# A change to a kernel

A Trainium2 kernel in Tile. Each change is traced through the code before it is run; then its result is given, and at the end why.

## The reference

~~~python
import numpy as np
import jax
import jax.numpy as jnp
def _softmax(x, axis=-1):
    return jax.nn.softmax(x, axis=axis)
def _gelu(x):
    return jax.nn.gelu(x, approximate=True)
def _silu(x):
    return jax.nn.silu(x)
def _sigmoid(x):
    return jax.nn.sigmoid(x)
def _layernorm(x, axis=-1, eps=1e-05):
    m = jnp.mean(x, axis=axis, keepdims=True)
    v = jnp.var(x, axis=axis, keepdims=True)
    return (x - m) / jnp.sqrt(v + eps)
def _scatter_add(tgt, idx, src, axis=0):
    return tgt.at[idx].add(src)
def _segment_sum(src, seg, n):
    return jax.ops.segment_sum(src, seg, n)
kernel_name = 'mk_seq_preln_d1_jaxref_r4_ae8c2d'
def setup_inputs(seed: int=0):
    np.random.seed(seed)
    _w = jnp.asarray
    def _L0_attn_setup():
        import jax, jax.numpy as jnp
        import numpy as np
        B, N, DIM, H = (2, 512, 256, 16)
        DH = DIM // H
        SCALE = DH ** (-0.5)
        def _rotary_emb(n, d, dtype):
            inv_freq = 1.0 / 10000.0 ** (jnp.arange(0, d, 2, dtype=jnp.float32) / d)
            freqs = jnp.outer(jnp.arange(n, dtype=jnp.float32), inv_freq)
            return jnp.concatenate([freqs, freqs], axis=-1).astype(dtype)
        def _rotate_half(x):
            x1, x2 = jnp.split(x, 2, axis=-1)
            return jnp.concatenate([-x2, x1], axis=-1)
        def _apply_rotary(freqs, t):
            return t * jnp.cos(freqs) + _rotate_half(t) * jnp.sin(freqs)
        key = jax.random.key(seed)
        ks = jax.random.split(key, 4)
        x = jax.random.normal(ks[0], (B, N, DIM), dtype=jnp.float32)
        Wq = jax.random.normal(ks[1], (DIM, DIM), dtype=jnp.float32) * DIM ** (-0.5)
        Wkv = jax.random.normal(ks[2], (DIM, DIM), dtype=jnp.float32) * DIM ** (-0.5)
        Wout = jax.random.normal(ks[3], (DIM, DIM), dtype=jnp.float32) * DIM ** (-0.5)
        bout = jnp.zeros((DIM,), dtype=jnp.float32)
        return {'x': x, 'Wq': Wq, 'Wkv': Wkv, 'Wout': Wout, 'bout': bout}
    _L0_attn_in = _L0_attn_setup()
    def _L0_ffn_setup():
        import jax, jax.numpy as jnp
        import numpy as np
        B, S, D = (4, 1024, 256)
        DD = 4 * D
        N_EXPERTS = 8
        CAPACITY = 1.0
        LN_EPS = 1e-05
        key = jax.random.key(seed)
        ks = jax.random.split(key, 8)
        s1 = 1.0 / np.sqrt(D)
        s2 = 1.0 / np.sqrt(DD)
        return {'x': jax.random.normal(ks[0], (B, S, D), jnp.float32), 'gate_w': jax.random.normal(ks[1], (N_EXPERTS, D), jnp.float32) * 0.02, 'ln_w': jnp.ones((D,), jnp.float32), 'ln_b': jnp.zeros((D,), jnp.float32), 'fc1s': jax.random.normal(ks[2], (N_EXPERTS, DD, D), jnp.float32) * s1, 'b1s': jax.random.normal(ks[3], (N_EXPERTS, DD), jnp.float32) * s1, 'fc2s': jax.random.normal(ks[4], (N_EXPERTS, D, DD), jnp.float32) * s2, 'b2s': jax.random.normal(ks[5], (N_EXPERTS, D), jnp.float32) * s2}
    _L0_ffn_in = _L0_ffn_setup()
    _d = {'L0_attn_x': _L0_attn_in['x'], 'L0_attn_Wq': _L0_attn_in['Wq'], 'L0_attn_Wkv': _L0_attn_in['Wkv'], 'L0_attn_Wout': _L0_attn_in['Wout'], 'L0_attn_bout': _L0_attn_in['bout'], 'L0_ffn_gate_w': _L0_ffn_in['gate_w'], 'L0_ffn_ln_w': _L0_ffn_in['ln_w'], 'L0_ffn_ln_b': _L0_ffn_in['ln_b'], 'L0_ffn_fc1s': _L0_ffn_in['fc1s'], 'L0_ffn_b1s': _L0_ffn_in['b1s'], 'L0_ffn_fc2s': _L0_ffn_in['fc2s'], 'L0_ffn_b2s': _L0_ffn_in['b2s']}
    _x0 = _d['L0_attn_x']
    _d['L0_attn_x'] = jax.random.normal(jax.random.fold_in(jax.random.key(seed), 1), (8, 1024, 256), dtype=_x0.dtype)
    del _x0
    return _d
def reference(L0_attn_x, L0_attn_Wq, L0_attn_Wkv, L0_attn_Wout, L0_attn_bout, L0_ffn_gate_w, L0_ffn_ln_w, L0_ffn_ln_b, L0_ffn_fc1s, L0_ffn_b1s, L0_ffn_fc2s, L0_ffn_b2s):
    def _L0_attn_ref(x, Wq, Wkv, Wout, bout):
        import jax, jax.numpy as jnp
        import numpy as np
        B, N, DIM, H = (2, 512, 256, 16)
        DH = DIM // H
        SCALE = DH ** (-0.5)
        def _rotary_emb(n, d, dtype):
            inv_freq = 1.0 / 10000.0 ** (jnp.arange(0, d, 2, dtype=jnp.float32) / d)
            freqs = jnp.outer(jnp.arange(n, dtype=jnp.float32), inv_freq)
            return jnp.concatenate([freqs, freqs], axis=-1).astype(dtype)
        def _rotate_half(x):
            x1, x2 = jnp.split(x, 2, axis=-1)
            return jnp.concatenate([-x2, x1], axis=-1)
        def _apply_rotary(freqs, t):
            return t * jnp.cos(freqs) + _rotate_half(t) * jnp.sin(freqs)
        b, n, dim = x.shape
        q = x @ Wq
        kv = x @ Wkv
        split = lambda t: t.reshape(b, n, H, DH).transpose(0, 2, 1, 3).reshape(b * H, n, DH)
        q, kv = (split(q), split(kv))
        freqs = _rotary_emb(n, DH, x.dtype)[None]
        q = _apply_rotary(freqs, q)
        kv = _apply_rotary(freqs, kv)
        q = q * SCALE
        att = jnp.einsum('bmd,bnd->bmn', q, kv)
        attn = jax.nn.softmax(att, axis=-1)
        out = jnp.einsum('bij,bjd->bid', attn, kv)
        out = out.reshape(b, H, n, DH).transpose(0, 2, 1, 3).reshape(b, n, dim)
        return out @ Wout + bout
    def _L0_ffn_ref(x, gate_w, ln_w, ln_b, fc1s, b1s, fc2s, b2s):
        import jax, jax.numpy as jnp
        import numpy as np
        B, S, D = (4, 1024, 256)
        DD = 4 * D
        N_EXPERTS = 8
        CAPACITY = 1.0
        LN_EPS = 1e-05
        og_shape = x.shape
        d = og_shape[-1]
        xf = x.reshape(-1, d)
        bs = xf.shape[0]
        n = gate_w.shape[0]
        k = int(bs * CAPACITY) // n
        scores = jax.nn.softmax(xf @ gate_w.T, axis=-1)
        vals, idx = jax.lax.top_k(scores.T, k)
        kept_w = vals.T
        kept_idx = idx.T
        flat_idx = kept_idx.reshape(-1)
        y = xf[flat_idx].reshape(k, n, d)
        mu = y.mean(-1, keepdims=True)
        var = ((y - mu) ** 2).mean(-1, keepdims=True)
        y = (y - mu) * jax.lax.rsqrt(var + LN_EPS) * ln_w + ln_b
        h = jnp.einsum('knd,nfd->knf', y, fc1s) + b1s
        h = jax.nn.gelu(h, approximate=True)
        out = jnp.einsum('knf,ndf->knd', h, fc2s) + b2s
        out = out * kept_w[..., None]
        xf = xf.at[flat_idx].add(out.reshape(k * n, d))
        return xf.reshape(og_shape)
    x = L0_attn_x
    x = x + _L0_attn_ref(_layernorm(x, axis=-1), L0_attn_Wq, L0_attn_Wkv, L0_attn_Wout, L0_attn_bout)
    x = x + _L0_ffn_ref(_layernorm(x, axis=-1), L0_ffn_gate_w, L0_ffn_ln_w, L0_ffn_ln_b, L0_ffn_fc1s, L0_ffn_b1s, L0_ffn_fc2s, L0_ffn_b2s)
    return x
_drawn_inputs = setup_inputs
def setup_inputs(seed=0):
    import zlib
    import numpy as np
    out = dict(_drawn_inputs(seed))
    spreads = {'L0_attn_bout': (0.0, 0.1), 'L0_ffn_ln_w': (1.0, 0.6), 'L0_ffn_ln_b': (0.0, 0.8)}
    factors = {'L0_ffn_b1s': 8.0, 'L0_ffn_b2s': 8.0}
    for name, (base, spread) in spreads.items():
        noise = np.random.default_rng([zlib.crc32(name.encode()), seed]).standard_normal(out[name].shape)
        drawn = base * np.exp(spread * noise) if base else spread * noise
        out[name] = jnp.asarray(drawn.astype(out[name].dtype))
    for name, factor in factors.items():
        out[name] = (out[name] * factor).astype(out[name].dtype)
    return out
~~~

## The kernel

This version passes the check below.

~~~python
from contextlib import ExitStack
import concourse.bass as bass
import concourse.tile as tile
from concourse import mybir
from concourse.masks import make_identity
from concourse._compat import with_exitstack
F32 = mybir.dt.float32
F32R = mybir.dt.float32r
BF16 = mybir.dt.bfloat16
I32 = mybir.dt.int32
AF = mybir.ActivationFunctionType
ALU = mybir.AluOpType
AX = mybir.AxisListType
PSUM = bass.MemoryType.PSUM
DRAM = bass.MemoryType.DRAM
P = 128
H = 16
DH = 16
HS = 32
EPS = 1e-5
@with_exitstack
def preln_attention_moe_kernel(
    ctx: ExitStack,
    tc: tile.TileContext,
    x: bass.AP,
    wq: bass.AP,
    wkv: bass.AP,
    wout: bass.AP,
    bout: bass.AP,
    gate_t: bass.AP,
    ln_w: bass.AP,
    ln_b: bass.AP,
    fc1_t: bass.AP,
    b1_t: bass.AP,
    fc2_t: bass.AP,
    b2: bass.AP,
    cos_t: bass.AP,
    sin_t: bass.AP,
    out: bass.AP,
):
    nc = tc.nc
    B, N, D = x.shape
    E = gate_t.shape[1]
    FF = fc1_t.shape[2]
    T = N // P
    DC = D // P
    FC = FF // P
    NT = B * T
    K = B * N // E
    KT = K // P
    ROW = D + E
    NG = H // 4
    QW = 512
    assert DC == 2 and T == 8 and N == 2 * QW and K % (4 * P) == 0 and KT <= 8
    const = ctx.enter_context(tc.tile_pool(name="const", bufs=1))
    dram = ctx.enter_context(tc.tile_pool(name="scratch", bufs=1, space=DRAM))
    rows_d = dram.tile([B * N, ROW], F32, name="rows_d")
    out_rows = out.rearrange("b n d -> (b n) d")
    ident = const.tile([P, P], F32, name="ident")
    make_identity(nc, ident)
    mhalf = const.tile([P, T], F32, name="mhalf")
    nc.gpsimd.memset(mhalf, -0.5)
    scores = const.tile([P, E, NT], F32, name="scores")
    with ExitStack() as actx:
        wts = actx.enter_context(tc.tile_pool(name="wts", bufs=1))
        side = actx.enter_context(tc.tile_pool(name="side", bufs=2))
        one = actx.enter_context(tc.tile_pool(name="one", bufs=1))
        kq = actx.enter_context(tc.tile_pool(name="kq", bufs=3))
        prob = actx.enter_context(tc.tile_pool(name="prob", bufs=6))
        small = actx.enter_context(tc.tile_pool(name="small", bufs=2))
        ps_e = actx.enter_context(tc.tile_pool(name="ps_e", bufs=2, space=PSUM))
        ps_m = actx.enter_context(tc.tile_pool(name="ps_m", bufs=4, space=PSUM))
        actx.enter_context(tc.manual_schedule())
        T2 = T // 2
        LEAD = 15
        xt_first = side.tile([P, T2, D], F32, tag="x", name="x_0_0")
        nc.sync.dma_start(xt_first, x[0, 0:QW, :].rearrange("(t p) d -> p t d", p=P))
        wqkv = wts.tile([P, DC, 2, D], F32, name="wqkv")
        nc.scalar.dma_start(wqkv[:, :, 0, :], wq.rearrange("(c p) d -> p c d", p=P))
        nc.scalar.dma_start(wqkv[:, :, 1, :], wkv.rearrange("(c p) d -> p c d", p=P))
        cos = wts.tile([P, T, DH // 2], F32, name="cos")
        nc.sync.dma_start(cos, cos_t.rearrange("(t p) d -> p t d", p=P))
        sin = wts.tile([P, T, 2, DH // 2], F32, name="sin")
        nc.sync.dma_start(
            sin.rearrange("p t a d -> p t (a d)"), sin_t.rearrange("(t p) d -> p t d", p=P)
        )
        wo = wts.tile([P, DC, D], F32, name="wo")
        gate = wts.tile([P, DC, HS], F32, name="gate")
        bo = wts.tile([P, D], F32, name="bo")
        VS = DH + 1
        v_bufs = []
        for i in range(2):
            t_ = wts.tile([P, T, H * VS + HS - VS], F32, name=f"v{i}")
            (nc.vector if i == 0 else nc.gpsimd).memset(t_, 1.0)
            v_bufs.append(t_)
        blank = prob.tile([P, 2, QW], F32, tag="e", name="blank")
        nc.vector.memset(blank, 0.0)
        top_bufs = []
        for i in range(2):
            t_ = wts.tile([P, 2, QW], F32R, name=f"top{i}")
            nc.vector.tensor_copy(t_, blank)
            top_bufs.append(t_)
        ones_f = wts.tile([P, P], F32, name="ones_f")
        nc.vector.memset(ones_f, 1.0)
        ones_r = wts.tile([P, P], F32R, name="ones_r")
        nc.vector.tensor_copy(ones_r, ones_f)
        def load_late_weights():
            nc.sync.dma_start(wo, wout.rearrange("(c p) d -> p c d", p=P))
            nc.gpsimd.memset(gate, 0.0)
            nc.sync.dma_start(gate[:, :, 0:E], gate_t.rearrange("(c p) e -> p c e", p=P))
            nc.sync.dma_start(bo, bout.to_broadcast([P, D]))
        halves, outs, grp = {}, {}, {}
        class Task:
            def __init__(self, gen, after=None, batch=None):
                self.gen, self.after, self.batch = gen, after, batch
                self.ready, self.kind = -(10**6), "s"
            def advance(self, now):
                got = next(self.gen, None)
                if got is None:
                    self.kind = None
                    if self.after is not None:
                        self.after()
                elif isinstance(got, tuple):
                    self.ready, self.kind = got[0], "s"
                elif isinstance(got, int):
                    self.ready, self.kind = now + got, "s"
                else:
                    self.kind = got
        def row_stats(src, tag):
            mv = small.tile([P, T2, 2], F32, tag=f"mv_{tag}", name=f"mv_{tag}")
            for t in range(T2):
                if t % 2 == 0:
                    yield "s"
                st = small.tile([P, nc.vector.BN_STATS_DIM], F32, tag="bnst", name="bnst", bufs=4)
                nc.vector.bn_stats(st, src[:, t, :])
                nc.vector.bn_aggr(mv[:, t, :], st)
            ve = small.tile([P, T2], F32, tag=f"ve_{tag}", name=f"ve_{tag}")
            nc.gpsimd.tensor_scalar(ve, mv[:, :, 1], EPS, None, ALU.add)
            rstd = small.tile([P, T2], F32, tag=f"rs_{tag}", name=f"rs_{tag}")
            nc.gpsimd.tensor_tensor(rstd, ve, mhalf[:, 0:T2], ALU.pow)
            return mv, rstd
        def again(stats):
            mv, rstd = stats
            var = small.tile([P, T2], F32, tag="ve_c", name="ve_c")
            nc.gpsimd.tensor_tensor(var, rstd, rstd, ALU.mult)
            nc.gpsimd.tensor_tensor(var, var, mv[:, :, 1], ALU.mult)
            nc.gpsimd.tensor_scalar(var, var, EPS, None, ALU.add)
            rstd2 = small.tile([P, T2], F32, tag="rs_c", name="rs_c")
            nc.gpsimd.tensor_tensor(rstd2, var, mhalf[:, 0:T2], ALU.pow)
            return rstd2
        def scaled(eng, dst, src, stats):
            mv, rstd = stats
            for t in range(T2):
                eng.tensor_scalar(
                    dst[:, t, :], src[:, t, :], mv[:, t, 0:1], rstd[:, t : t + 1],
                    ALU.subtract, ALU.mult,
                )
        def transposed(src):
            pt = ps_m.tile([P, QW], F32, tag="m", name="ps_t")
            for t in range(T2):
                nc.tensor.transpose(pt[:, t * P : (t + 1) * P], src(t), ident)
            return pt
        def rotate(b, t, pp, qk):
            hd = DH // 2
            first = b == 0
            eng = nc.vector if first else nc.gpsimd
            if first:
                pe = side.tile([P, 2 * D], F32, tag="pe", name="pe")
                raw = pp
            else:
                pe = side.tile([P, 2 * D], F32, tag="pe", name="pe")
                nc.scalar.copy(pe, pp)
                raw = pe
            v4 = raw.rearrange("p (h a d) -> p h a d", a=2, d=hd)
            u = side.tile([P, 2 * H, DH], F32, tag="u", name="u")
            for a in range(2):
                s3 = sin[:, t, a, :].unsqueeze(1).to_broadcast([P, 2 * H, hd])
                eng.tensor_tensor(u[:, :, a * hd : (a + 1) * hd], v4[:, :, 1 - a, :], s3, ALU.mult)
            c4 = cos[:, t, :].unsqueeze(1).unsqueeze(1).to_broadcast([P, 2 * H, 2, hd])
            eng.tensor_tensor(pe.rearrange("p (h a d) -> p h a d", a=2, d=hd), v4, c4, ALU.mult)
            nc.gpsimd.tensor_tensor(
                qk.rearrange("p a d -> p (a d)"), pe, u.rearrange("p h d -> p (h d)"), ALU.add
            )
            kd = v_bufs[b % 2][:, t, 0 : H * VS].rearrange("p (h d) -> p h d", d=VS)[:, :, 0:DH]
            nc.gpsimd.tensor_copy(kd, qk[:, 1, :].rearrange("p (h d) -> p h d", d=DH))
        def write_halves(d, rows, cols, hi, lo, keys):
            for part, src_t in enumerate((hi, lo)):
                pair = slice(part, None, 2) if keys else slice(2 * part, 2 * part + 2)
                nc.sync.dma_start(
                    d[rows, pair, cols], src_t.bitcast(F32).unsqueeze(1).to_broadcast([P, 2, QW])
                )
        def split_halves(b, hf, c, s, pt):
            q_d, k_d, _ = halves[b]
            first = b == 0 and c == 0
            hi = side.tile([P, QW], F32R, tag="hi", name="hi")
            lo = side.tile([P, QW], F32R, tag="lo", name="lo")
            full = None
            if first:
                nc.scalar.copy(hi, pt)
                nc.vector.tensor_tensor(lo, pt, hi.bitcast(F32), ALU.subtract)
            if not first or s == 1:
                full = side.tile([P, QW], F32, tag="full", name="full")
                nc.scalar.copy(full, pt)
            if not first:
                nc.gpsimd.tensor_copy(hi, full)
                nc.gpsimd.tensor_tensor(lo, full, hi.bitcast(F32), ALU.subtract)
            rows = slice(c * P, (c + 1) * P)
            if s == 0:
                write_halves(q_d[hf], rows, slice(0, QW), hi, lo, False)
            else:
                write_halves(k_d, rows, slice(hf * QW, (hf + 1) * QW), hi, lo, True)
            return full
        def split_steps(b, hf, c, full):
            dif = side.tile([P, QW], F32, tag="u", name="dif")
            nc.gpsimd.tensor_copy(dif[:, 0:P], full[:, 0:P])
            nc.gpsimd.tensor_tensor(dif[:, P:QW], full[:, P:QW], full[:, 0 : QW - P], ALU.subtract)
            hi = side.tile([P, QW], F32R, tag="hi", name="dhi")
            lo = side.tile([P, QW], F32R, tag="lo", name="dlo")
            nc.gpsimd.tensor_copy(hi, dif)
            nc.gpsimd.tensor_tensor(lo, dif, hi.bitcast(F32), ALU.subtract)
            write_halves(
                halves[b][2], slice(c * P, (c + 1) * P), slice(hf * QW, (hf + 1) * QW), hi, lo, True
            )
        def load_x(b, hf):
            xt = side.tile([P, T2, D], F32, tag="x", name=f"x_{b}_{hf}")
            nc.sync.dma_start(
                xt, x[b, hf * QW : (hf + 1) * QW, :].rearrange("(t p) d -> p t d", p=P)
            )
            return xt
        def prologue(b):
            q_d = dram.tile([2, D, 4, QW], F32, tag="q_d", name=f"q_d{b}", bufs=2)
            k_d = dram.tile([D, 4, N], F32, tag="k_d", name=f"k_d{b}", bufs=2)
            s_d = dram.tile([D, 4, N], F32, tag="s_d", name=f"s_d{b}", bufs=2)
            halves[b] = (q_d, k_d, s_d)
            if b == 0:
                xts = [xt_first, load_x(b, 1)]
            else:
                xts = [load_x(b, hf) for hf in range(2)]
                yield 6
            qks = []
            def normalised(hf):
                stats = yield from row_stats(xts[hf], "a")
                scaled(nc.vector if b == 0 else nc.gpsimd, xts[hf], xts[hf], stats)
            yield from normalised(0)
            yield 3
            for hf in range(2):
                yield "x"
                xnT = one.tile([P, DC, QW], F32, tag="T", name=f"xnT_{b}_{hf}")
                for c in range(DC):
                    pt = transposed(lambda t: xts[hf][:, t, c * P : (c + 1) * P])
                    nc.scalar.copy(xnT[:, c, :], pt)
                qk = side.tile([P, T2, 2, D], F32, tag="qk", name=f"qk_{b}_{hf}")
                qks.append(qk)
                if hf == 0:
                    yield (2 * T * NG * (b - 1) + 1,)
                other = normalised(1) if hf == 0 else None
                for j in range(T2):
                    if other is not None:
                        kind = next(other, None)
                        if kind is not None:
                            yield kind
                    yield "x"
                    pp = ps_m.tile([P, QW], F32, tag="m", name="ps_p")
                    for c in range(DC):
                        nc.tensor.matmul(
                            pp,
                            lhsT=xnT[:, c, j * P : (j + 1) * P],
                            rhs=wqkv[:, c].rearrange("p a d -> p (a d)"),
                            start=(c == 0),
                            stop=(c == DC - 1),
                        )
                    rotate(b, T2 * hf + j, pp, qk[:, j])
            for c in range(DC):
                fulls = []
                for hf in range(2):
                    for s in range(2):
                        yield "x"
                        pt = transposed(lambda j: qks[hf][:, j, s, c * P : (c + 1) * P])
                        full = split_halves(b, hf, c, s, pt)
                    if hf == 1:
                        ready[(b, c)] = True
                    if b > 0 or c > 0:
                        yield 2
                        split_steps(b, hf, c, full)
                        yield 2
                    fulls.append(full)
                if b == 0 and c == 0:
                    for hf in range(2):
                        yield "s"
                        split_steps(b, hf, c, fulls[hf])
                steps_ready[(b, c)] = True
        def load_keys(i):
            b, g = divmod(i, NG)
            k = kq.tile([P, 2, N], F32R, tag="k", name=f"k_{i}", bufs=2)
            for pair in range(2):
                d0 = DH * (4 * g + 2 * pair)
                nc.sync.dma_start(
                    k.bitcast(F32)[:, pair, :],
                    halves[b][1][d0 : d0 + 2 * DH].rearrange("d j n -> (d j) n"),
                )
            grp[i] = {"k": k, "q": []}
        def load_steps(i):
            b, g = divmod(i, NG)
            k = kq.tile([P, 2, N], F32R, tag="s", name=f"s_{i}", bufs=2)
            for pair in range(2):
                d0 = DH * (4 * g + 2 * pair)
                nc.sync.dma_start(
                    k.bitcast(F32)[:, pair, :],
                    halves[b][2][d0 : d0 + 2 * DH].rearrange("d j n -> (d j) n"),
                )
            grp[i]["steps"] = k
        def load_queries(i, hf):
            b, g = divmod(i, NG)
            q = kq.tile([P, 2, QW], F32R, tag="q", name=f"q_{i}_{hf}", bufs=4)
            for pair in range(2):
                d0 = DH * (4 * g + 2 * pair)
                nc.sync.dma_start(
                    q.bitcast(F32)[:, pair, :],
                    halves[b][0][hf, d0 : d0 + 2 * DH].rearrange("d j n -> (d j) n"),
                )
            grp[i]["q"].append(q)
        def row_max(i, step, h):
            t, kh = divmod(step, 2)
            k, q = grp[i]["k"], grp[i]["q"][t // T2]
            if step % T == 0 and h == 0:
                grp[i]["nm"] = small.tile([P, 2, 4, T2], F32, tag="nm", name="nm")
            pt = ps_m.tile([P, QW], F32, tag="m", name="ps_x")
            r, j = 64 * (h % 2), t % T2
            nc.tensor.matmul(
                pt,
                lhsT=q[r : r + 64, h // 2, j * P : (j + 1) * P],
                rhs=k[r : r + 64, h // 2, kh * QW : (kh + 1) * QW],
                start=True,
                stop=True,
            )
            nc.vector.tensor_reduce(
                grp[i]["nm"][:, kh, h, j : j + 1], pt, AX.X, ALU.max, negate=True
            )
        def lay_max(i, hf):
            nm = grp[i]["nm"]
            both = small.tile([P, 4, T2], F32, tag="both", name="both")
            nc.vector.tensor_reduce(both, nm.rearrange("p k h t -> p h t k"), AX.X, ALU.min)
            parts = small.tile([P, 4, 2, T2], F32R, tag="parts", name="parts")
            nc.scalar.copy(parts[:, :, 0, :], both)
            nc.gpsimd.tensor_tensor(
                parts[:, :, 1, :], both, parts[:, :, 0, :].bitcast(F32), ALU.subtract
            )
            yield 2
            yield "y"
            pt = ps_m.tile([P, QW], F32, tag="m", name="ps_l")
            nc.tensor.transpose(
                pt[0 : 8 * T2, 0:P],
                parts.bitcast(F32).rearrange("p h s t -> p (h s t)"),
                ident,
            )
            rows = small.tile([8 * T2, P], F32, tag="mrows", name="mrows")
            nc.scalar.copy(rows, pt[0 : 8 * T2, 0:P])
            top_d = dram.tile([2, 2, 2, QW], F32, tag="top_d", name="top_d", bufs=2)
            nc.sync.dma_start(
                top_d.rearrange("a h s (t q) -> (a h s t) q", q=P), rows
            )
            for h in range(2):
                nc.sync.dma_start(
                    top_bufs[hf].bitcast(F32)[64 * h : 64 * h + 2],
                    top_d[:, h].rearrange("a s q -> s a q"),
                )
        def score_pass(i, half, kt, h, last, pt):
            k, q = grp[i]["steps"], grp[i]["q"][half]
            r, pair = 64 * (h % 2), h // 2
            nc.tensor.matmul(
                pt[:, h % 2, :],
                lhsT=ones_r[r : r + 64, :]
                if last
                else k[r : r + 64, pair, kt * P : (kt + 1) * P],
                rhs=(top_bufs[half] if last else q)[r : r + 64, pair, :],
                start=not last and kt % T2 == 0,
                stop=last or kt % T2 != 0,
                skip_group_check=True,
            )
        score_tiles = {}
        def step_pair(pair, max_job, exp_job):
            e0, e1 = 2 * pair, 2 * pair + 1
            if exp_job is None:
                for h in (e0, e1):
                    row_max(*max_job, h)
                return None
            first = exp_job[2] % T2 == 0
            if first:
                score_tiles[pair] = ps_e.tile([P, 2, QW], F32, tag="e", name="ps_s")
            pt = score_tiles[pair]
            if max_job is not None:
                row_max(*max_job, e0)
            score_pass(*exp_job, e1, False, pt)
            score_pass(*exp_job, e0, False, pt)
            if first:
                score_pass(*exp_job, e1, True, pt)
                score_pass(*exp_job, e0, True, pt)
            e = prob.tile([P, 2, QW], F32, tag="e", name="e")
            nc.scalar.activation(
                e.rearrange("p h q -> p (h q)"),
                pt.rearrange("p h q -> p (h q)"),
                AF.Exp,
                scale=DH**-0.5,
            )
            if max_job is not None:
                row_max(*max_job, e1)
            return e
        def weigh_values(i, half, chunk):
            b, g = divmod(i, NG)
            pa = ps_m.tile([P, QW], F32, tag="m", name="ps_av")
            for n, (kt, es) in enumerate(chunk):
                for h in range(4):
                    c = VS * (4 * g + h)
                    nc.tensor.matmul(
                        pa[HS * h : HS * (h + 1), :],
                        lhsT=v_bufs[b % 2][:, kt, c : c + HS],
                        rhs=es[h // 2][:, h % 2, :],
                        start=(n == 0),
                        stop=(n == len(chunk) - 1),
                    )
            if chunk[0][0] == 0:
                grp[i]["av"] = small.tile([P, QW], F32, tag="av", name="av")
                nc.scalar.copy(grp[i]["av"], pa)
            else:
                av = grp[i]["av"]
                part = small.tile([P, QW], F32, tag="avp", name="avp", bufs=3)
                nc.scalar.copy(part, pa)
                end = i == B * NG - 1 and half == 1 and chunk[-1][0] == T - 1
                (nc.vector if end else nc.gpsimd).tensor_tensor(av, av, part, ALU.add)
                if chunk[-1][0] == T - 1:
                    urgent.append(Task(divide(i, half, av)))
        def divide(i, half, av):
            b, g = divmod(i, NG)
            yield 4
            yield "y"
            pt = ps_m.tile([P, T2, 4, HS], F32, tag="m", name="ps_d")
            for t in range(T2):
                nc.tensor.transpose(
                    pt[:, t].rearrange("p h d -> p (h d)"), av[:, t * P : (t + 1) * P], ident
                )
            if b not in outs:
                outs[b] = side.tile([P, T, D], F32, tag="ao", name=f"ao_{b}")
            rden = small.tile([P, T2, 4, 1], F32, tag="rden", name="rden")
            nc.vector.reciprocal(rden, pt[:, :, :, DH : DH + 1])
            dst = outs[b][:, T2 * half : T2 * (half + 1), 4 * g * DH : 4 * (g + 1) * DH]
            nc.vector.tensor_tensor(
                dst.rearrange("p t (h d) -> p t h d", h=4),
                pt[:, :, :, 0:DH],
                rden.to_broadcast([P, T2, 4, DH]),
                ALU.mult,
            )
            finished[(i, half)] = True
        finished = {}
        residuals = {}
        def residual(b, hf):
            if (b, hf) not in residuals:
                pool, tag = (side, "x") if b == B - 1 else (one, "xr")
                xt = pool.tile([P, T2, D], F32, tag=tag, name=f"xr_{b}_{hf}")
                nc.sync.dma_start(
                    xt, x[b, hf * QW : (hf + 1) * QW, :].rearrange("(t p) d -> p t d", p=P)
                )
                residuals[(b, hf)] = xt
            return residuals[(b, hf)]
        def add_bias(xt):
            nc.gpsimd.tensor_tensor(xt, xt, bo.unsqueeze(1).to_broadcast([P, T2, D]), ALU.add)
        def epilogue(b, hf):
            ao = outs[b]
            tok = slice(hf * QW, (hf + 1) * QW)
            last = b == B - 1
            eng = nc.vector if last else nc.gpsimd
            xt = residual(b, hf)
            if not last:
                yield 6
                add_bias(xt)
            yield "x"
            aoT = one.tile([P, DC, QW], F32, tag="aoT", name=f"aoT_{b}_{hf}")
            for c in range(DC):
                pt = transposed(lambda t: ao[:, T2 * hf + t, c * P : (c + 1) * P])
                nc.scalar.copy(aoT[:, c, :], pt)
            for t2 in range(T2 // 2):
                yield "x"
                po = ps_m.tile([P, 2, D], F32, tag="m", name="ps_o")
                for j in range(2):
                    t = 2 * t2 + j
                    for c in range(DC):
                        nc.tensor.matmul(
                            po[:, j, :],
                            lhsT=aoT[:, c, t * P : (t + 1) * P],
                            rhs=wo[:, c, :],
                            start=(c == 0),
                            stop=(c == DC - 1),
                        )
                sl = xt[:, 2 * t2 : 2 * t2 + 2, :]
                nc.vector.tensor_tensor(sl, po, sl, ALU.add)
            stats = yield from row_stats(xt, "b")
            xf = one.tile([P, T2, D], F32, tag="xf", name=f"xf_{b}_{hf}")
            scaled(eng, xf, xt, stats)
            nc.gpsimd.tensor_tensor(xt, xt, xf, ALU.add)
            nc.sync.dma_start(out[b, tok, :].rearrange("(t p) d -> p t d", p=P), xt)
            yield 2
            rows = side.tile([P, T2, ROW], F32, tag="rows", name=f"rows_{b}_{hf}")
            rstd2 = again(stats)
            def rows_scaled():
                for t in range(T2):
                    eng.tensor_scalar(
                        rows[:, t, 0:D], xf[:, t, :], rstd2[:, t : t + 1], None, ALU.mult
                    )
            if not last:
                rows_scaled()
            yield "x"
            xfT = one.tile([P, DC, QW], F32, tag="aoT", name=f"xfT_{b}_{hf}")
            for c in range(DC):
                pt = transposed(lambda t: xf[:, t, c * P : (c + 1) * P])
                nc.scalar.copy(xfT[:, c, :], pt)
            yield "y"
            pg = ps_m.tile([P, QW], F32, tag="m", name="ps_g")
            for c in range(DC):
                for t in range(T2):
                    nc.tensor.matmul(
                        pg[HS * t : HS * (t + 1), 0:P],
                        lhsT=gate[:, c, :],
                        rhs=xfT[:, c, t * P : (t + 1) * P],
                        start=(c == 0),
                        stop=(c == DC - 1),
                    )
            lg = small.tile([P, P], F32, tag="lg", name="lg")
            nc.scalar.copy(lg, pg[:, 0:P])
            yield "y"
            pl = ps_m.tile([P, QW], F32, tag="m", name="ps_gt")
            nc.tensor.transpose(pl[:, 0:P], lg, ident)
            pl = pl[:, 0:P].rearrange("p (t e) -> p t e", t=T2)[:, :, 0:E]
            lm = small.tile([P, T2], F32, tag="lm", name="lm")
            nc.vector.tensor_reduce(lm, pl, AX.X, ALU.max)
            z = small.tile([P, T2, E], F32, tag="z", name="z")
            nc.vector.tensor_tensor(
                z, pl, lm.unsqueeze(2).to_broadcast([P, T2, E]), ALU.subtract
            )
            nc.scalar.activation(z, z, AF.Exp)
            yield "s"
            sm = small.tile([P, T2], F32, tag="sm", name="sm")
            nc.vector.tensor_reduce(sm, z, AX.X, ALU.add)
            rs = small.tile([P, T2], F32, tag="rsm", name="rsm")
            nc.vector.reciprocal(rs, sm)
            sc = rows[:, :, D:ROW]
            nc.vector.tensor_tensor(sc, z, rs.unsqueeze(2).to_broadcast([P, T2, E]), ALU.mult)
            t0 = b * T + hf * T2
            eng.tensor_copy(scores[:, :, t0 : t0 + T2].rearrange("p e t -> p t e"), sc)
            if last:
                rows_scaled()
            nc.sync.dma_start(
                rows_d[t0 * P : (t0 + T2) * P, :].rearrange("(t p) d -> p t d", p=P), rows
            )
        urgent, starts, ends = [], [], []
        n_steps = B * NG * 2 * T
        ready, steps_ready = {}, {}
        def run_pieces(s, heavy, light=True):
            for tasks in (urgent, starts, ends):
                first = tasks is not urgent
                for task in list(tasks)[: 1 if first else None]:
                    if task.ready > s or task.kind == "x" and heavy < 1:
                        continue
                    if task.kind == "y" and not light:
                        continue
                    if task.kind == "x":
                        heavy -= 1
                    task.advance(s)
                    if task.kind is None:
                        tasks.remove(task)
        def finish(tasks):
            while tasks:
                task = tasks[0]
                task.advance(0)
                if task.kind is None:
                    tasks.remove(task)
        early = -(10**6)
        loads = []
        for i in range(B * NG):
            needs = (i // NG, i % NG // (NG // DC))
            loads.append((16 * (i - 1) - LEAD + 1 if i > 1 else early, 0, ready, needs, load_keys, (i,)))
            loads.append((16 * (i - 1) + 1 if i > 1 else early + 1, 2, steps_ready, needs, load_steps, (i,)))
            for hf in range(2):
                n = 2 * i + hf
                loads.append((8 * (n - 3) if n > 3 else early, 1, ready, needs, load_queries, (i, hf)))
        loads.sort(key=lambda job: (job[0], job[5][0], job[1]))
        def run_loads(s):
            while loads and loads[0][0] <= s and loads[0][2].get(loads[0][3]):
                job = loads.pop(0)
                job[4](*job[5])
        starts.append(Task(prologue(0)))
        while not ready.get((0, 0)):
            starts[0].advance(0)
        run_loads(-(10**6))
        load_late_weights()
        before = []
        for s in range(-LEAD, n_steps + 1):
            i, step = divmod(s, 2 * T)
            b, g = divmod(i, NG)
            half, kt = divmod(step, T)
            m = s + LEAD
            mi, mstep = divmod(m, 2 * T)
            with_max, with_exp = m < n_steps, 0 <= s < n_steps
            if with_max and mstep == 0 and mi not in grp or with_exp and "steps" not in grp[i]:
                finish(starts)
                run_loads(s)
            if s == 0 or s > 0 and g == NG - 1 and step == T:
                nb = b + 1 + (s > 0)
                if nb < B:
                    starts.append(Task(prologue(nb)))
            if s > 0 and g == 0 and step == 0:
                while ends and ends[0].batch < b - 1:
                    finish([ends[0]])
                    ends.pop(0)
            run_loads(s)
            if with_exp or with_max:
                es = []
                for pair in range(2):
                    es.append(
                        step_pair(
                            pair,
                            (mi, mstep) if with_max else None,
                            (i, half, kt) if with_exp else None,
                        )
                    )
                if with_exp:
                    if s % 2 == 0 and before:
                        weigh_values(*before[0][:2], [c[2] for c in before])
                        before = []
                    before.append((i, half, (kt, es)))
            elif before:
                weigh_values(*before[0][:2], [c[2] for c in before])
            if with_max and mstep % T == T - 1:
                task = Task(lay_max(mi, mstep // T))
                urgent.append(task)
                task.advance(s)
            if s in (n_steps - 16, n_steps - 10):
                for hf in range(2):
                    xt = residual(B - 1, hf)
                    if s == n_steps - 10:
                        add_bias(xt)
            odd = s % 2 == 1 or not with_max or not with_exp
            run_pieces(s, 1 if odd else 0, odd)
            for hf in range(2):
                if s >= 0 and b < B and finished.pop((NG * b + NG - 1, hf), None):
                    ends.append(Task(epilogue(b, hf), batch=b))
                if b > 0 and finished.pop((NG * b - 1, hf), None):
                    ends.append(Task(epilogue(b - 1, hf), batch=b - 1))
        finish(urgent)
        for hf in range(2):
            if finished.pop((NG * B - 1, hf), None):
                ends.append(Task(epilogue(B - 1, hf)))
        finish(ends)
    wpool = ctx.enter_context(tc.tile_pool(name="wpool", bufs=2))
    sel = ctx.enter_context(tc.tile_pool(name="sel", bufs=1))
    it = ctx.enter_context(tc.tile_pool(name="it", bufs=2))
    act = ctx.enter_context(tc.tile_pool(name="act", bufs=2))
    hot = ctx.enter_context(tc.tile_pool(name="hot", bufs=2))
    weights = {}
    def load_weights(e):
        w1 = wpool.tile([P, DC, FF], F32, tag="w1", name=f"w1_{e}")
        nc.sync.dma_start(w1, fc1_t[e].rearrange("(c p) f -> p c f", p=P))
        w2 = wpool.tile([P, FC, D], F32, tag="w2", name=f"w2_{e}")
        nc.sync.dma_start(w2, fc2_t[e].rearrange("(c p) d -> p c d", p=P))
        weights[e] = (w1, w2)
    load_weights(0)
    lnw = sel.tile([P, DC], F32, name="lnw")
    nc.scalar.dma_start(lnw, ln_w)
    lnb = sel.tile([P, DC], F32, name="lnb")
    nc.scalar.dma_start(lnb, ln_b)
    b1 = sel.tile([P, E * FC], F32, name="b1")
    nc.scalar.dma_start(b1, b1_t)
    b2b = sel.tile([P, E, D], F32, name="b2b")
    nc.scalar.dma_start(
        b2b.rearrange("p e d -> p (e d)"),
        b2.rearrange("e d -> (e d)").unsqueeze(0).to_broadcast([P, E * D]),
    )
    ones = sel.tile([P, P], F32, name="ones")
    nc.gpsimd.memset(ones, 1.0)
    earlier = sel.tile([P, P], F32, name="earlier")
    nc.gpsimd.affine_select(
        out=earlier, in_=ones, compare_op=ALU.is_gt, fill=0.0, base=0,
        pattern=[[1, P]], channel_multiplier=-1,
    )
    carry = sel.tile([P, 2 * E, NT], F32, name="carry")
    nc.gpsimd.memset(carry, 1.0)
    nc.gpsimd.memset(carry[:, :, 0:1], 0.0)
    lane_i = sel.tile([P, P], I32, name="lane_i")
    nc.gpsimd.iota(lane_i, pattern=[[1, P]], base=0, channel_multiplier=0)
    lane = sel.tile([P, P], BF16, name="lane")
    nc.vector.tensor_copy(lane, lane_i)
    part_i = sel.tile([P, 1], I32, name="part_i")
    nc.gpsimd.iota(part_i, pattern=[[0, 1]], base=0, channel_multiplier=1)
    part = sel.tile([P, 1], F32, name="part")
    nc.vector.tensor_copy(part, part_i)
    with tc.tile_pool(name="ps_sel", bufs=2, space=PSUM) as ps_sel:
        thr = sel.tile([P, E], I32, name="thr")
        nc.vector.memset(thr, 0)
        for bit in range(29, -1, -1):
            cand = it.tile([P, E], I32, tag="cand", name="cand")
            nc.vector.tensor_scalar(cand, thr, 1 << bit, None, ALU.bitwise_or)
            ge = it.tile([P, E, NT], F32, tag="ge", name="ge")
            nc.vector.tensor_tensor(
                ge, scores, cand.bitcast(F32).unsqueeze(2).to_broadcast([P, E, NT]), ALU.is_ge
            )
            cnt = it.tile([P, E], F32, tag="cnt", name="cnt")
            nc.vector.tensor_reduce(cnt, ge, AX.X, ALU.add)
            tot = ps_sel.tile([P, E], F32, tag="tot", name="tot")
            nc.tensor.matmul(tot, lhsT=ones, rhs=cnt, start=True, stop=True)
            keep = it.tile([P, E], I32, tag="keep", name="keep")
            nc.vector.tensor_scalar(
                keep, tot, float(K) - 0.5, float(1 << bit), ALU.is_ge, ALU.mult
            )
            nc.vector.tensor_tensor(thr, thr, keep, ALU.bitwise_or)
        above = sel.tile([P, 2, E, NT], F32, name="above")
        thr_b = thr.bitcast(F32).unsqueeze(2).to_broadcast([P, E, NT])
        nc.vector.tensor_tensor(above[:, 0], scores, thr_b, ALU.is_gt)
        nc.vector.tensor_tensor(above[:, 1], scores, thr_b, ALU.is_equal)
        per_tile = ps_sel.tile([P, 2, E * NT], F32, tag="cum", name="per_tile")
        in_tile = ps_sel.tile([P, 2, E * NT], F32, tag="cum", name="in_tile")
        for s in range(2):
            src = above[:, s].rearrange("p e t -> p (e t)")
            nc.tensor.matmul(per_tile[:, s, :], lhsT=ones, rhs=src, start=True, stop=True)
            nc.tensor.matmul(in_tile[:, s, :], lhsT=earlier, rhs=src, start=True, stop=True)
        pertile = sel.tile([P, 2 * E, NT], F32, name="pertile")
        nc.scalar.copy(
            pertile.rearrange("p r t -> p (r t)"), per_tile.rearrange("p s c -> p (s c)")
        )
        upto = sel.tile([P, 2 * E, NT], F32, name="upto")
        nc.vector.tensor_tensor_scan(
            upto.rearrange("p r t -> p (r t)"),
            carry.rearrange("p r t -> p (r t)"),
            pertile.rearrange("p r t -> p (r t)"),
            0.0,
            ALU.mult,
            ALU.add,
        )
        rank = sel.tile([P, 2 * E, NT], F32, name="rank")
        nc.vector.tensor_tensor(rank, upto, pertile, ALU.subtract)
        rank_f = rank.rearrange("p r t -> p (r t)")
        nc.vector.tensor_tensor(
            rank_f, in_tile.rearrange("p s c -> p (s c)"), rank_f, ALU.add
        )
    n_above = upto[:, 0:E, NT - 1 : NT].to_broadcast([P, E, NT])
    tie_rank = sel.tile([P, E, NT], F32, name="tie_rank")
    nc.vector.tensor_tensor(tie_rank, rank[:, E : 2 * E, :], n_above, ALU.add)
    in_k = sel.tile([P, E, NT], F32, name="in_k")
    nc.vector.tensor_scalar(in_k, tie_rank, float(K) - 0.5, None, ALU.is_lt)
    nc.vector.tensor_tensor(above[:, 1], above[:, 1], in_k, ALU.mult)
    FAR = 64.0 * P
    place = sel.tile([P, E, NT], F32, name="place")
    nc.vector.tensor_scalar(place, rank[:, 0:E, :], FAR, None, ALU.subtract)
    nc.vector.tensor_tensor(place, place, above[:, 0], ALU.mult)
    nc.vector.tensor_scalar(tie_rank, tie_rank, FAR, None, ALU.subtract)
    nc.vector.tensor_tensor(tie_rank, tie_rank, above[:, 1], ALU.mult)
    nc.vector.tensor_tensor(place, place, tie_rank, ALU.add)
    place_i = sel.tile([P, E, NT], I32, name="place_i")
    nc.vector.tensor_scalar(place_i, place, FAR, None, ALU.add)
    part_of = sel.tile([P, 2, E, NT], I32, name="part_of")
    nc.vector.tensor_scalar(part_of[:, 0], place_i, 127, None, ALU.bitwise_and)
    nc.vector.tensor_scalar(part_of[:, 1], place_i, 7, None, ALU.logical_shift_right)
    split = sel.tile([P, 2, E, NT], BF16, name="split")
    nc.vector.tensor_copy(split, part_of)
    ps_t = ctx.enter_context(tc.tile_pool(name="ps_t", bufs=1, space=PSUM))
    ps_h = ctx.enter_context(tc.tile_pool(name="ps_h", bufs=3, space=PSUM))
    ps_o = ctx.enter_context(tc.tile_pool(name="ps_o", bufs=2, space=PSUM))
    ps_i = ctx.enter_context(tc.tile_pool(name="ps_i", bufs=1, space=PSUM))
    def token_list(e):
        low = hot.tile([P, NT, P], BF16, tag="low", name=f"low_{e}")
        nc.vector.tensor_tensor(
            low,
            split[:, 0, e, :].unsqueeze(2).to_broadcast([P, NT, P]),
            lane.unsqueeze(1).to_broadcast([P, NT, P]),
            ALU.is_equal,
        )
        high = hot.tile([P, NT, KT], BF16, tag="high", name=f"high_{e}")
        nc.vector.tensor_tensor(
            high,
            split[:, 1, e, :].unsqueeze(2).to_broadcast([P, NT, KT]),
            lane[:, 0:KT].unsqueeze(1).to_broadcast([P, NT, KT]),
            ALU.is_equal,
        )
        ids = hot.tile([P, NT, 2, KT], BF16, tag="ids", name=f"ids_{e}")
        nc.vector.tensor_scalar(ids[:, :, 0, :], high, part, None, ALU.mult)
        nc.vector.tensor_tensor(
            ids[:, :, 1, :],
            high,
            lane[:, 0:NT].unsqueeze(2).to_broadcast([P, NT, KT]),
            ALU.mult,
        )
        pi = ps_i.tile([P, 2, KT], F32, tag="pi", name="ps_i")
        for t in range(NT):
            nc.tensor.matmul(
                pi.rearrange("p a k -> p (a k)"),
                lhsT=low[:, t, :],
                rhs=ids[:, t].rearrange("p a k -> p (a k)"),
                start=(t == 0),
                stop=(t == NT - 1),
            )
        base = it.tile([P, KT], F32, tag="base", name="base")
        nc.vector.tensor_scalar(base, pi[:, 1, :], float(P), None, ALU.mult)
        idx = it.tile([P, KT], I32, tag="idx", name=f"idx_{e}", bufs=3)
        nc.vector.tensor_tensor(idx, pi[:, 0, :], base, ALU.add)
        return idx
    def gather(e, idx, half):
        g = act.tile([P, 4, ROW], F32, tag="g", name=f"g_{e}_{half}")
        for j in range(4):
            t = 4 * half + j
            nc.gpsimd.indirect_dma_start(
                out=g[:, j, :],
                out_offset=None,
                in_=rows_d[:, :],
                in_offset=bass.IndirectOffsetOnAxis(ap=idx[:, t : t + 1], axis=0),
            )
        return g
    def expert(e, idx, half, g):
        w1, w2 = weights[e]
        pt = ps_t.tile([P, DC, 4, P], F32, tag="pt", name="ps_y")
        for c in range(DC):
            for j in range(4):
                nc.tensor.transpose(pt[:, c, j, :], g[:, j, c * P : (c + 1) * P], ident)
        yT = act.tile([P, DC, 512], F32, tag="yT", name=f"yT_{e}_{half}")
        for c in range(DC):
            nc.vector.tensor_scalar(
                yT[:, c, :],
                pt[:, c].rearrange("p j q -> p (j q)"),
                lnw[:, c : c + 1],
                lnb[:, c : c + 1],
                ALU.mult,
                ALU.add,
            )
        hT = act.tile([P, FC, 512], F32, tag="hT", name=f"hT_{e}_{half}")
        for f in range(FC):
            ph = ps_h.tile([P, 512], F32, tag="ph", name="ps_h")
            for c in range(DC):
                nc.tensor.matmul(
                    ph,
                    lhsT=w1[:, c, f * P : (f + 1) * P],
                    rhs=yT[:, c, :],
                    start=(c == 0),
                    stop=(c == DC - 1),
                )
            nc.scalar.activation(
                hT[:, f, :], ph, AF.Gelu_apprx_tanh, bias=b1[:, e * FC + f : e * FC + f + 1]
            )
        for j in range(4):
            t = 4 * half + j
            po = ps_o.tile([P, D], F32, tag="po", name="ps_o")
            for f in range(FC):
                nc.tensor.matmul(
                    po,
                    lhsT=hT[:, f, j * P : (j + 1) * P],
                    rhs=w2[:, f, :],
                    start=(f == 0),
                    stop=(f == FC - 1),
                )
            o = act.tile([P, D], F32, tag="o", name="o", bufs=4)
            nc.vector.tensor_tensor(o, po, b2b[:, e, :], ALU.add)
            nc.vector.tensor_scalar(o, o, g[:, j, D + e : D + e + 1], None, ALU.mult)
            nc.gpsimd.indirect_dma_start(
                out=out_rows[:, :],
                out_offset=bass.IndirectOffsetOnAxis(ap=idx[:, t : t + 1], axis=0),
                in_=o,
                in_offset=None,
                compute_op=ALU.add,
            )
    n_half = KT // 4
    jobs = [(e, half) for e in range(E) for half in range(n_half)]
    lists = {0: token_list(0)}
    gathered = gather(0, lists[0], 0)
    for n, (e, half) in enumerate(jobs):
        if half == 0 and e + 1 < E:
            load_weights(e + 1)
            lists[e + 1] = token_list(e + 1)
        now = gathered
        if n + 1 < len(jobs):
            e2, half2 = jobs[n + 1]
            gathered = gather(e2, lists[e2], half2)
        expert(e, lists[e], half, now)
def _rotary_tables(n, d):
    import numpy as np
    power = (np.arange(0, d, 2, dtype=np.float32) / np.float32(d)).astype(np.float64)
    inv = np.float32(1.0) / np.power(10000.0, power).astype(np.float32)
    freq = np.outer(np.arange(n, dtype=np.float32), inv).astype(np.float32).astype(np.float64)
    cos, sin = np.cos(freq).astype(np.float32), np.sin(freq).astype(np.float32)
    return cos, np.concatenate([-sin, sin], axis=1)
def kernel(**inputs):
    import numpy as np
    import concourse.bacc as bacc
    from concourse.bass_utils import run_bass_kernel_spmd
    a = {k: np.asarray(v) for k, v in inputs.items()}
    x = a["L0_attn_x"]
    d = x.shape[2]
    n_exp, ff = a["L0_ffn_b1s"].shape
    cos, sin = _rotary_tables(x.shape[1], DH)
    arrays = {
        "x": x,
        "wq": a["L0_attn_Wq"],
        "wkv": a["L0_attn_Wkv"],
        "wout": a["L0_attn_Wout"],
        "bout": a["L0_attn_bout"].reshape(1, d),
        "gate_t": a["L0_ffn_gate_w"].T,
        "ln_w": a["L0_ffn_ln_w"].reshape(d // P, P).T,
        "ln_b": a["L0_ffn_ln_b"].reshape(d // P, P).T,
        "fc1_t": a["L0_ffn_fc1s"].transpose(0, 2, 1),
        "b1_t": a["L0_ffn_b1s"].reshape(n_exp * ff // P, P).T,
        "fc2_t": a["L0_ffn_fc2s"].transpose(0, 2, 1),
        "b2": a["L0_ffn_b2s"],
        "cos_t": cos,
        "sin_t": sin,
    }
    arrays = {f"in_{k}": np.ascontiguousarray(v) for k, v in arrays.items()}
    nc = bacc.Bacc("TRN2", target_bir_lowering=False, num_devices=1)
    args = [
        nc.dram_tensor(k, v.shape, mybir.dt.from_np(v.dtype), kind="ExternalInput").ap()
        for k, v in arrays.items()
    ]
    args.append(nc.dram_tensor("out_0", x.shape, F32, kind="ExternalOutput").ap())
    with tile.TileContext(nc) as tc:
        preln_attention_moe_kernel(tc, *args)
    r = run_bass_kernel_spmd(nc, [arrays], core_ids=[0])
    return r.results[0]["out_0"]
~~~

## The check

Each version is built for the chip and then run in the instruction-level simulator with its race detector on. The run must end, and the outputs must be finite and agree with the reference within bounds. A version can fail by a data race, a semaphore race, a deadlock, NaN or inf, wrong values, a read of memory that it has not written, or a refusal by the build. The simulator fills memory that was never written with NaN and refuses most reads of bytes that still belong to an earlier tile. Tile gives a tile its slot at its first write; tiles of one tag take their slots in the order in which the code first writes them, while other ready work may be reordered; a deadlock over slots is found when the kernel is built. The race detector takes semaphore waits and drains, with what follows from them, as order. Queue order serves between TensorE's matmuls and transposes, except in the row-tile case below; on another engine it does not order a compute instruction's write after an earlier compute instruction's read, whatever the distance. It also counts as data races, when nothing orders them, two engines on one PSUM bank and 32-partition quadrant, reads included; two matmuls from different row tiles of one tiling mode into one bank and quadrant; and two Pool instructions in which different Q7 cores both read or both write the same 16 partitions, the cores being counted from each operand's start partition. A wait on an engine's compute instruction covers its earlier compute instructions. Most reads of SBUF or PSUM bytes last written under another tensor's name are refused, padding included.

## Change 1, to the kernel above

~~~diff
--- before.py
+++ after.py
@@ -602,7 +602,7 @@
             if with_max and mstep == 0 and mi not in grp or with_exp and "steps" not in grp[i]:
                 finish(starts)
                 run_loads(s)
-            if s == 0 or s > 0 and g == NG - 1 and step == T:
+            if s == 0 or s > 0 and g == NG - 1 and step == 0:
                 nb = b + 1 + (s > 0)
                 if nb < B:
                     starts.append(Task(prologue(nb)))
~~~

### Trace

1. The diff has one hunk, in the main loop. The condition that appends `Task(prologue(nb))` moves from `step == T` (8) to `step == 0` of group `g == NG - 1`. No shape or operand changes. What moves is when `prologue(nb)` enters `starts`. That generator touches `v_bufs[nb % 2]`, the scratch tags `q_d`, `k_d`, `s_d`, and the `side` tags x, qk, pe, u, hi, lo, full.

2. Constants: T = 8, NG = 4, LEAD = 15, so a batch spans 64 steps. The append for nb = b+2 moves from s = 64b+56 to s = 64b+48. `prologue(1)` is still appended at s = 0.

3. Does the earlier append start the work earlier? `run_pieces` uses `list(tasks)[: 1 if first else None]` with `first = tasks is not urgent`, so only the head of `starts` advances. A second prologue waits there until the first is removed. The finish times are therefore needed.

4. `prologue(1)` by hand, with "x" only on odd s: s=0 loads x, `yield 6`. Statistics at 6, 7, 8, `yield 3`. At 11 "x"; at 13 the transposes and the tuple yield. At 14 "s", 15 "x", 17 j=0, 18 "x", 19, 21, 23 for j=1..3. At 25 the second half's transposes; 27, 29, 31, 33 its projections. At 35, 37 the first `split_halves` pair, 39 `split_steps`, 41 "x", 43, 45. At 45 `ready[(1, 0)]` is set. 47 `split_steps`, 49 `steps_ready`. Then c=1: 51, 53, 55, 57, 59, 61, 63, and the generator ends at 65. Urgent tasks use only "y", and `ends` comes after `starts`, so neither takes the slot.

5. `prologue(2)` becomes head at s=66 under either condition, with the same parity. Its offsets repeat: `ready[(2, 0)]` at 111, end at 131. `prologue(3)` begins at 132, with `ready[(3, 0)]` at 132+45 = 177.

6. Does the tuple yield protect `v_bufs`? `yield (2 * T * NG * (b - 1) + 1,)` holds the rotations of batch nb until s = 64(nb-1)+1, one step after the last `weigh_values` of batch nb-2 at s = 64(nb-1). It holds in `run_pieces`, through `task.ready > s`. But `finish` calls `task.advance(0)` in a loop and never looks at `ready`.

7. When does `finish(starts)` run? On `with_max and mstep == 0 and mi not in grp or with_exp and "steps" not in grp[i]`. Batch 1: mi=4 at s=49; keys were loadable after 45, so no call. Batch 2: mi=8 at s=113; ready at 111, loaded at 112, no call. Batch 3: mi=12 at m=192, s=177. The test precedes `run_pieces` of s=177, where `ready[(3, 0)]` would be set, so 12 is not in `grp` and `finish(starts)` is called.

8. What is in `starts` at s=177? Before the change `prologue(4)` was appended at 184, so only `prologue(3)` was drained. Now the append is at s = 128+48 = 176 (b=2, g=3, step=0, nb=4). The list is [prologue(3), prologue(4)], and `while tasks` drains both.

9. Consequence: all eight `rotate(4, ...)` calls are emitted at s=177 and copy batch 4's keys into `v_bufs[4 % 2]` = `v_bufs[0]`. Batch 2 also uses `v_bufs[0]`. Its group 3 covers s=176..191, and the chunk (176,177) is only weighed at s=178. All eight chunks of heads 12..15, both halves, multiply batch 2's probabilities by batch 4's values.

10. Is this a race or a deadlock instead? Both accesses are to one tile, and Tile derives its waits from traced order, so the reads simply follow the new writes. Scratch `q_d`, `k_d`, `s_d` of batch 2: the last loads for i=11 have keys 146 (keys), 160 (queries), 161 (steps), so they were emitted. The x and qk tiles of batch 3 are fully consumed when `prologue(3)` ends. No cycle appears, and bytes are written and finite; the ones column is untouched.

11. Size: 64 of 256 attention channels for all 1024 tokens of batch 2 are averages over another sequence. These pass through `wo` into the residual and the gate scores, where they can also shift the expert choice.

12. The forecast is wrong values, certain on every schedule since the emission order is fixed in Python. The remaining doubt is whether the bound could absorb the error, since averages over many keys are small.

Verdict before the run: it gives wrong values (chance of passing: 6 in 100).

### Result

The version gave wrong values.

~~~text
output 0 (8, 1024, 256): relative error 4.618e-02 (under 2e-2 is asked for); farthest at (2, 868, 193): -0.6551076173782349 for -1.9980690479278564
~~~

## Trying a fix

Steps 7 to 9 found this fault: `finish(starts)` at s=177 drains `prologue(4)`, queued at 176, past its tuple yield into `v_bufs[0]`, which batch 2 still reads. The message fits: output 0 is wrong with relative error 4.618e-02, farthest at (2, 868, 193), in batch 2, channel 193 near heads 12 to 15.

~~~diff
--- before.py
+++ after.py
@@ -601,5 +601,6 @@
             with_max, with_exp = m < n_steps, 0 <= s < n_steps
             if with_max and mstep == 0 and mi not in grp or with_exp and "steps" not in grp[i]:
-                finish(starts)
+                finish(starts[:1])
+                del starts[:1]
                 run_loads(s)
             if s == 0 or s > 0 and g == NG - 1 and step == 0:
~~~

Only `prologue(3)` is drained at s=177. `prologue(4)` then advances through `run_pieces`, and its tuple yield holds its rotations until 193, after the last weighing of batch 2 at 192. By hand count, `ready` for batches 4 to 7 comes at 223, 289, 355 and 421, before the needs at 241, 305, 369 and 433, so no later drain should occur. The risk is a miscount, or slots and the epilogue order in the slightly shifted schedule; both look small. Chance of passing: 92 in 100.

The patched version passed the check.

The pass confirms that draining one task at s=177 is enough for the check. The hand-counted times it does not show, and the patched version was not run on a chip. The patch cures the fault and keeps the earlier append. `finish` still skips `ready`, so a drained head loses its own hold; that is the other place to mend. The cause ties "channel 193" to "heads 12 to 15", but `wo` mixes all channels, so an output channel names no head.

## Why change 1 failed

The rule comes from the code: `finish` calls `task.advance(0)` while any task remains and never reads `task.ready`, so the hold by the tuple yield works only in `run_pieces`.

The passing kernel has the same `finish`. There the append at `step == T` fell at 184, after the drain, so only `prologue(3)` was in the list.

A chip would be harmed too (not run): the program itself orders the overwrite first.

The trace in hindsight. The forecast was right, by the real cause. Steps 6 to 9 decided it, and they hold.

Recounted: `ready` at offset 45 and end at offset 65; heads at 66 and 132; 111 for batch 2 and 177 for batch 3; drain tests at 49 and 113 not firing; the last loads of batch 2 due at 146, 160 and 161; eight chunks weighed after the overwrite.

The result settles the doubt in step 12: the error exceeds the 2e-2 bound. It also agrees with step 10, since wrong values were reported and neither a race nor a deadlock. The patched version bears out step 8: with the second task left out of the drain and the append kept at `step == 0`, the check passes. No step rested on left-out lines.

To carry over. When a generator task is queued earlier, check every place that drains the queue, not only the paced runner: a drain that ignores the task's ready step can emit its writes before the last reads of the buffer it reuses.
